# A change to a kernel

A Trainium2 kernel in raw Bass. Each change is traced through the code before it is run; then its result is given, and at the end why.

## The inputs

From the reference program:

~~~python
kernel_name = 'mk_conv_preact_d4_conv_nchw16_r2_c6fa05'
~~~

The reference program's inputs, by name, type and shape:

~~~text
x: float32 [8, 16, 112, 112]
L0_conv_w_qkv: float32 [48, 16]
L0_conv_w_proj: float32 [16, 16]
L0_conv_b_proj: float32 [16]
L0_conv_rel_pos_h: float32 [7, 1]
L0_conv_rel_pos_w: float32 [7, 1]
L1_conv_weight: float32 [16, 144]
L2_conv_W: float32 [4, 4, 48, 48, 3, 3]
L2_conv_b: float32 [4, 4, 48]
L3_conv_weight_int8: float32 [16, 16, 3, 3]
L3_conv_scale_weight: float32 [16]
L3_conv_bias: float32 [16]
~~~

## The kernel

This version passes the check below. Parts that the changes do not touch are left out, as marked.

~~~python
import numpy as np
import concourse.bass as bass
from concourse import mybir
from contextlib import ExitStack
FP32 = mybir.dt.float32
BF16 = mybir.dt.bfloat16
ALU = mybir.AluOpType
ACT = mybir.ActivationFunctionType
AX = mybir.AxisListType
B, CH, H, W = 8, 16, 112, 112
PW = 4
WPX = PW * PW
BLK = 8
BROWS = H // 4
XW = W // 2
BP = BLK * CH
WROWS = BROWS // PW
CHUNK = PW * XW
NWIN = XW // PW
SUBS = 2
SW = NWIN // SUBS
NSUB = WROWS * SUBS
G = H // 2
HG = G // 2
XP = W + 2
EPS = 1e-5
COLS, ROWS = 4, 4
RIGHT, UP, DOWN = 0, 1, 2
NQ = 4
QG = G // NQ
QX = W // NQ
QN = QG * QX
BG = QG // 2
BX = W // 2
def swapped(strip, half):
    return (strip + 2 * half) % NQ
def cell_outs(col, row):
    if col == COLS - 1:
        return [RIGHT] if row == ROWS - 1 else [DOWN]
    return {0: [DOWN, RIGHT], ROWS - 1: [UP, RIGHT]}.get(row, [DOWN, UP, RIGHT])
def has_pair(col, row):
    return col > 0
def has_single(col, row):
    return col == 0 or 0 < row < ROWS - 1
CELLS = [(c, r) for c in range(COLS) for r in range(ROWS)]
LAST = (COLS - 1, ROWS - 1)
HALF_OF = {(0, 0): 1, (0, 1): 0, (0, 2): 1, (1, 0): 2, (1, 1): 0, (2, 0): 1, (2, 1): 0, (3, 0): 1, (3, 1): 0}
INPUT = ("input", 2)
def out_place(col, row, out):
    if out == RIGHT:
        return ("pair", row, 0)
    if out == UP:
        return ("pair", row - 1, 1)
    return ("half", HALF_OF[col, row]) if (col, row) in HALF_OF else ("pair", 3, 1)
def in_places(col, row):
    if col == 0:
        return [INPUT if row == 0 else out_place(0, row - 1, DOWN)]
    got = [("pair", row, 0), ("pair", row, 1)]
    return got + ([out_place(col, row - 1, DOWN)] if has_single(col, row) else [])
def single_place(col, row):
    return in_places(col, row)[-1]
def strips_of(col, row, u):
    return (u, u + 2) if has_single(col, row) else (2 * u, 2 * u + 1)
ORDER = """
# ... lines 65 to 69 left out
def unit(text):
    return (int(text[0]), int(text[1])), "RUD".index(text[2]), int(text[3])
def units(text):
    return [unit(t) for t in text.split()]
UNITS = units(ORDER)
UNITS_F = [unit(t) for t in ORDER.split() if t[4:] != "*"]
UNITS_L = [unit(t) for t in ORDER.split() if t[4:] == "*"]
NF, NB, NL = len(UNITS_F), len(UNITS), len(UNITS_L)
NS = NF + (B - 1) * NB + NL
def units_in(m):
    return (UNITS_F if m < 0 else UNITS_L if m == B - 1 else UNITS) if isinstance(m, int) else UNITS
def starts(m, k):
    done = units_in(m)
    return done[k][0] not in [cell for cell, _, _ in done[:k]]
def unit_base(m):
    return 0 if isinstance(m, int) and m < 0 else m * NB + NF
def n_dmas(key):
    return 2 if key[0] == "pair" else 6
# ... lines 88 to 90 left out
    def wrote(m, what, key):
        n[key] = n.get(key, 0) + n_dmas(key)
        need[m, what] = [(key, n[key])]
# ... lines 94 to 103 left out
HALOS = count_halos()
def halo_values(m, what):
    if isinstance(m, int):
        return [(key, 16 * v) for key, v in HALOS[m, what]]
    got = []
    for (key, v), (_, v1) in zip(HALOS[0, what], HALOS[1, what]):
        for j in range(B - 2):
            assert (key, v + j * (v1 - v)) in HALOS[j, what]
        got.append((key, m * (16 * (v1 - v)) + 16 * v))
    return got
PE_FIRST = {0: [("qkv", 0, 0), ("conv1", 0, 0), ("conv1", 1, 0), ("mean2", 0, 0), ("var2", 0, 0), ("qkv", 1, 0)],
# ... lines 115 to 120 left out
PE_MID = {0: [("qkv", 1, 0)], 4: [("proj", 0, 0), ("qkv", 2, 0)], 12: [("proj", 1, 0)], 13: [("qkv", 3, 0)],
# ... lines 122 to 126 left out
PE_BEFORE = {0: [("qkv", 1, 0)], 4: [("proj", 0, 0), ("qkv", 2, 0)], 12: [("proj", 1, 0)], 13: [("qkv", 3, 0)],
# ... lines 128 to 131 left out
ACT_FIRST = {0: [("qkv", 0, 0), ("halo", 1, 0), ("exp", 0, 0), ("qkv", 1, 0), ("exp", 1, 0)], 2: [("exp", 2, 0)],
# ... lines 133 to 137 left out
ACT_MID = {0: [("qkv", 1, 0), ("exp", 1, 0)], 3: [("exp", 2, 0)], 5: [("qkv", 2, 0)], 6: [("exp", 3, 0)],
# ... lines 139 to 142 left out
ACT_BEFORE = {0: [("qkv", 1, 0), ("exp", 1, 0)], 3: [("exp", 2, 0)], 5: [("qkv", 2, 0)], 6: [("exp", 3, 0)],
# ... lines 144 to 147 left out
SP_FIRST = {0: [("xb", 1), ("input", 0)], 30: [("xa", 2)], 38: [("conv1", 1)], 40: [("xb", 2)],
            47: [("input", 1)]}
SP_MID = {49: [("x3", -1), ("xa", 2)], 59: [("conv1", 1)], 62: [("xb", 2)], 65: [("input", 1)]}
SP_BEFORE = {49: [("x3", -1)], 59: [("conv1", 1)], 65: [("input", 1)]}
SP_LATE = {49: [("x3", -1)]}
SP_LAST = {4: [("last", 0)], 13: [("last", 1)], NL - 2: [("last", 2)]}
VEC_FIRST = {}
VEC_MID = {("w", 4): "31D1 00D0 00D1 23R0",
           ("s", 7): "01D0 01D1 01R0 01U0 01U1",
           ("w", 6): "02U0 02U1 01R1 02D0 10D0 02D1 02R0"}
FINISH_AT = ("s", 10)
MOVE_AT_FIRST, MOVE_AT = ("s", 2), ("w", 13)
VEC_LATE = """22U0 22D0 22D1 30D0 22R0 22R1 23U0 31D0 31D1 00D0 00D1 23R0 32D1 00R1 01D0 01D1 01R0 01U0 01R1 02D0
10D0 02D1 02R0 02R1 10R0 10R1 03U0 11U0 11D1 11R0 11R1 03R0 12D0 12R0 12R1 13U1"""
VEC_LAST = """22D1 30D1 31D0 31D1 23R1 32D1"""
SHARED_FIRST, SHARED_MID = [[u for text in at.values() for u in units(text)] for at in (VEC_FIRST, VEC_MID)]
SHARED_LATE, SHARED_LAST = units(VEC_LATE), units(VEC_LAST)
def shared_in(m):
    return {-1: SHARED_FIRST, B - 2: SHARED_LATE, B - 1: SHARED_LAST}.get(m, SHARED_MID) if isinstance(m, int) else SHARED_MID
def n_shared(m, end):
    return sum(done in shared_in(m) for done in units_in(m)[:end])
def vec_value(m, k):
    ahead, per = n_shared(-1, NF), len(SHARED_MID)
    if not isinstance(m, int):
        return m * per + ahead + n_shared(m, k + 1)
    if m < 0:
        return n_shared(m, k + 1)
    return ahead + min(m, B - 2) * per + (n_shared(B - 2, NB) if m == B - 1 else 0) + n_shared(m, k + 1)
def sides(m, first, mid, before, late={}, last={}):
    return {-1: first, B - 3: before, B - 2: late, B - 1: last}.get(m, mid) if isinstance(m, int) else mid
W_PAIR, W_SINGLE, _n = {}, {}, 0
for _c in CELLS:
    for _o in cell_outs(*_c):
        for _has, _at in ((has_pair, W_PAIR), (has_single, W_SINGLE)):
            if _has(*_c):
                _at[_c, _o] = _n
                _n += 3 * 32
W_ALL = _n
def conv_block(nc, xa, xs, wqkv, wproj, bproj, rel_bias, w1, wc, bc, w3, sw3, b3, g_all, ident, out):
    ctx = ExitStack()
    with ctx:
        def sb(name, shape, dt=FP32):
            return ctx.enter_context(nc.sbuf_tensor(name, shape, dt))
        def sem(name):
            return ctx.enter_context(nc.semaphore(name))
        x3_dram = nc.dram_tensor("x3_scratch", [B, 128, QG * W], FP32, kind="Internal").ap()
        P = [sb(f"pair{r}", [128, G, XP]) for r in range(ROWS)]
        S = [sb(f"half{k}", [128, HG, XP]) for k in range(3)]
        X2 = sb("stream2", [128, QG, W])
        X1 = sb("stream1", [128, QG, W])
        w_all = sb("w_cells", [128, W_ALL])
        w_c1 = sb("w_conv1", [128, 3 * 32])
        b_cell = sb("b_cells", [128, 3 * len(CELLS)])
        wq_sb = sb("w_qkv_sb", [BP, 3, BP])
        wp_sb = sb("w_proj_sb", [BP, 2, 2, 128])
        bp_sb = sb("b_proj_sb", [BP, 1])
        relb = sb("rel_bias_sb", [BP, WPX * WPX])
        ga = sb("g_all_sb", [128, 128])
        minus_half = sb("minus_half", [128, B])
        XA = sb("x_block", [BP, BROWS * XW])
        XB = sb("stream0", [128, QG, W])
        QKV = sb("qkv", [BP, 2, 3, CHUNK])
        E = sb("scores", [BP, 2, SW, WPX * WPX])
        mx = sb("score_max", [BP, SW * WPX])
        den = sb("softmax_sum", [BP, SW * WPX])
        att = sb("att", [BP, 3, CHUNK])
        st0 = sb("stats0", [BP, NQ, 6])
        st1 = sb("stats1", [BP, NQ, 6])
        st2 = sb("stats2", [128, NQ, 6])
        st3 = sb("stats3", [128, NQ, 6])
        mv0 = sb("meanvar0", [BP, 2])
        mv1 = sb("meanvar1", [BP, 2])
        mv2 = sb("meanvar2", [128, 2])
        cur3 = sb("meanvar3", [128, 4])
        all3 = sb("meanvar3_all", [128, 4, B])
        nm0 = sb("norm0", [BP, 4])
        nm1 = sb("norm1", [128, 4])
        nm2 = sb("norm2", [128, 4])
        nm3 = sb("norm3", [128, 4, B])
        dev1 = sb("deviation1", [BP, 1])
        eye_sb = sb("identity", [BP, BP])
        eye = eye_sb[:]
        ones = sb("ones", [128, 128])
        warm = sb("warm", [128, B])
        ext = sb("extremes", [128, 2, B])
        amx = sb("extreme", [128, 1])
        prmF = sb("prm_last", [128, 2, 2])
        scF = sb("scale_last", [128, 8])
        swF = sb("sw_last", [128, 2])
        conv_ps = ctx.enter_context(nc.psum_tensor("conv_banks", [128, 4, 512], FP32))
        side_ps = ctx.enter_context(nc.psum_tensor("side_banks", [128, 3, 512], FP32))
        stat_ps = ctx.enter_context(nc.psum_tensor("stat_bank", [128, 512], FP32))
        relw = E[:, 0, 0, :]
        def stat(k):
            return stat_ps[:, CHUNK + 16 * k:CHUNK + 16 * (k + 1)]
        proj_ps = stat_ps[:, 0:CHUNK]
        E_LEN = SW * WPX * WPX
        spare = [P[r][:].rearrange("p g x -> p (g x)") for r in range(2)]
        first_chunk_E = [E[:].rearrange("p s w a -> p (s w a)").rearrange("p (b n) -> p b n", b=WPX)] + [
            spare[r][0:BP, 0:2 * E_LEN].rearrange("p (b n) -> p b n", b=WPX) for r in range(2)]
        first_xn = [spare[0][0:BP, 2 * E_LEN + h * CHUNK:2 * E_LEN + (h + 1) * CHUNK] for h in range(2)]
        first_den = spare[0][0:BP, 2 * E_LEN + 2 * CHUNK:2 * E_LEN + 3 * CHUNK]
        first_rel = spare[0][0:BP, 2 * E_LEN + 3 * CHUNK:2 * E_LEN + 3 * CHUNK + WPX * WPX]
        at_max = 2 * E_LEN + 3 * CHUNK + WPX * WPX
        first_max = spare[0][0:BP, at_max:at_max + E_LEN // 2].rearrange("p (b n) -> p b n", b=WPX // 2)
        first_dens = [first_den, spare[0][0:BP, at_max + E_LEN // 2:at_max + E_LEN // 2 + CHUNK]]
        def first_E(j):
            lo = j % SUBS * SW * WPX
            return first_chunk_E[j // SUBS % 3][:, :, lo:lo + SW * WPX]
        def row_max(m):
            return m[:].unsqueeze(2).to_broadcast([BP, SW * WPX, WPX])
        def first_sum(kind, k):
            return conv_ps[0:BP, 2 * (kind == "num") + k % 2, 0:CHUNK]
        flat = [t[:].rearrange("p g x -> p (g x)") for t in (*P, *S)]
        XF = [flat[t][:, 0:G * W] for t in range(2)]
        VF = flat[2]
        Q = [flat[3].bitcast(BF16)[:, t * G * XP:(t + 1) * G * XP].rearrange("p (g x) -> p g x", g=G)
             for t in range(2)]
        QH = [flat[4 + t].bitcast(BF16).rearrange("p (g x) -> p g x", g=G) for t in range(2)]
        w3f = w_all[:, 0:12 * 128]
        w3b = w_all[:, 12 * 128:18 * 128].bitcast(BF16)
        amax_each = E[:].rearrange("p s w a -> p (s w a)")[:, 0:128]
        amax_ps = stat_ps[:, 0:128]
        consts_in = sem("consts_in")
        ga_in = sem("ga_in")
        zeroed = sem("zeroed")
        half_set = sem("half_set")
        warmed = sem("warmed")
        relb_ready = sem("relb_ready")
        x_in = sem("x_in")
        xb_in = sem("xb_in")
        w_in = sem("w_in")
        conv_done = sem("conv_done")
        relu_done = sem("relu_done")
        vec_relu_done = sem("vec_relu_done")
        added = sem("added")
        finished = sem("finished")
        conv1_done = sem("conv1_done")
        added1 = sem("added1")
        moved = sem("moved")
        side_chain = sem("side_chain")
        conv1_chain = sem("conv1_chain")
        main_chain = sem("main_chain")
        held = sem("held")
        sp_held = sem("sp_held")
        pe_held = sem("pe_held")
# ... lines 294 to 298 left out
        qkv_ready = sem("qkv_ready")
        scores_ready = sem("scores_ready")
        exp_done = sem("exp_done")
        att_ready = sem("att_ready")
        first_chain = sem("first_chain")
        first_max_ready = sem("first_max_ready")
# ... lines 305 to 330 left out
        out_stored = sem("out_stored")
        def wait_halos(eng, m, what, kinds=("pair", "half", "input")):
            for key, value in halo_values(m, what):
                if key[0] in kinds:
                    eng.wait_ge(halo[key], value)
        def unit_banks(k):
            return 2 * (k % 2)
        def unit_operands(k, cell, o, u, quarters):
# ... lines 339 to 342 left out
            for q in quarters:
                at = slice(32 * q, 32 * q + 32)
                top = BG * (q // 2)
                cols = slice(1 + BX * (q % 2), 1 + BX * (q % 2 + 1))
                b_ap = b_cell[at, bias:bias + 1]
                if key[0] == "half" and far:
                    for h in range(2):
                        yield (S[key[1]][64 * h:64 * h + 32, QG * u + top:QG * u + top + BG, cols],
                               conv_ps[at, n + h, 0:QN].rearrange("p (g j) -> p g j", j=BX), b_ap)
                    continue
                if key[0] == "half":
                    dst = S[key[1]][64 * u:64 * u + 32, :, cols].rearrange("p (b g) j -> p b g j", b=2
                                                                           )[:, :, top:top + BG]
                else:
                    own = P[key[1]][32 * key[2]:32 * key[2] + 32, :, cols]
                    if far:
                        dst = own.rearrange("p (b g) j -> p b g j", b=2)[:, :, QG * u + top:QG * u + top + BG]
                    else:
                        dst = own[:, HG * u:HG * (u + 1), :].rearrange("p (b g) j -> p b g j", b=2)[:, :, top:top + BG]
                yield dst, conv_ps[at, n:n + 2, 0:QN].rearrange("p b (g j) -> p b g j", j=BX), b_ap
        def send_side(eng, key, at):
            T, s = S[key[1]], halo[key]
            eng.dma_start(T[at + 32:at + 48, 1:HG], T[at + 16:at + 32, 0:HG - 1]).then_inc(s, 16)
            eng.dma_start(T[at + 48:at + 64, 0:HG - 1], T[at:at + 16, 1:HG]).then_inc(s, 16)
        def send_seam(eng, key, way):
            T, s = S[key[1]], halo[key]
            if way == 0:
                eng.dma_start(T[96:112, 0], T[16:32, HG - 1]).then_inc(s, 16)
            else:
                eng.dma_start(T[48:64, HG - 1], T[64:80, 0]).then_inc(s, 16)
        def send_half(eng, key):
            T, s = S[key[1]], halo[key]
            for at in (0, 64):
                send_side(eng, key, at)
            send_seam(eng, key, 0)
            send_seam(eng, key, 1)
        block = ctx.enter_context(nc.Block())
        @block.sync
        def _(sp):
            def load_x(i):
                if not (isinstance(i, int) and i == 0):
                    sp.wait_ge(xn_ready, i * WROWS)
                sp.dma_start(XA[:], xa[i]).then_inc(x_in, 16)
            def load_xb(i):
                if not (isinstance(i, int) and i == 0):
                    sp.wait_ge(added1, i * NQ)
                sp.dma_start(XB[:].rearrange("p g w -> p (g w)"), xs[i]).then_inc(xb_in, 16)
            def send_pair(key):
                T, own, s = P[key[1]], 32 * key[2], halo[key]
                at = 64 + own
                sp.dma_start(T[at:at + 16, 1:G], T[own + 16:own + 32, 0:G - 1]).then_inc(s, 16)
                sp.dma_start(T[at + 16:at + 32, 0:G - 1], T[own:own + 16, 1:G]).then_inc(s, 16)
            def send_input(i, which):
                sp.wait_ge(c_ready, i * 2 * NQ + (which + 1) * NQ)
                if isinstance(i, int) and i == 0:
                    send_side(sp, INPUT, 0)
                    send_seam(sp, INPUT, 0)
                else:
                    send_half(sp, INPUT)
            def side_step(m, kind, d):
# ... lines 403 to 413 left out
                elif kind == "last":
                    rows = 1 if d < 2 else 2
                    sp.wait_ge(conv_done, unit_base(m) + 1 + max(
                        k for k, (cell, _, _) in enumerate(units_in(m)) if cell[1] < rows))
                    if d == 0:
                        sp.sem_inc(sp_held, 1)
                        sp.wait_ge(x3_stored, (B - 1) * 16)
                    if d < 2:
# ... lines 422 to 425 left out
            def store_x3(i):
                sp.wait_ge(finished, i + 1)
                sp.dma_start(x3_dram[i], X2[:].rearrange("p g w -> p (g w)")).then_inc(x3_stored, 16)
            def load_last(t, first, end):
                for i in range(first, end):
                    o = 32 * (i % 4)
                    sp.dma_start(XF[t][o:o + 32].rearrange("p (q n) -> p q n", q=NQ),
                                 x3_dram[i].rearrange("(q p) n -> p q n", q=NQ)).then_inc(xf_in[t], 16)
            def body(m):
                for k, (cell, o, u) in enumerate(units_in(m)):
                    for kind, d in sides(m, SP_FIRST, SP_MID, SP_BEFORE, SP_LATE, SP_LAST).get(k, []):
                        side_step(m, kind, d)
                    if u == 1 and cell != LAST:
                        sp.wait_ge(relu_done, unit_base(m) + k + 1)
                        vec = [units_in(m).index((cell, o, h)) for h in range(2) if (cell, o, h) in shared_in(m)]
                        if vec:
                            sp.sem_inc(sp_held, 1)
                            sp.wait_ge(vec_relu_done, vec_value(m, vec[-1]))
                        key = out_place(*cell, o)
                        send_half(sp, key) if key[0] == "half" else send_pair(key)
# ... lines 446 to 454 left out
            load_x(1)
            sp.wait_ge(zeroed, N_ZERO)
            send_input(0, 0)
            body(-1)
# ... lines 459 to 469 left out
            def send_q(t, h):
                sp.wait_ge(q_ready, t * NQ + (HG // 14 + 1 if h == 0 else NQ))
                lo, hi = h * HG, (h + 1) * HG
                top, bot = max(lo, 1), min(hi, G - 1)
                for o in range(0, 128, 32):
                    sp.dma_start(QH[t][o:o + 16, top:hi, :], Q[t][o + 16:o + 32, top - 1:hi - 1, :]
                                 ).then_inc(q_halo[t][h], 16)
                    sp.dma_start(QH[t][o + 16:o + 32, lo:bot, :], Q[t][o:o + 16, lo + 1:bot + 1, :]
                                 ).then_inc(q_halo[t][h], 16)
            def store_out(n):
                first, end = OUT_PARTS[n]
                t = first // 14
                sp.wait_ge(summed, end)
                at = slice(4 * (first - 14 * t) * W, 4 * (end - 14 * t) * W)
                sp.dma_start(out[t][:, at], XF[t][:, at]).then_inc(out_stored, 16)
            send_q(0, 1)
            store_out(0)
            send_q(1, 0)
            store_out(1)
            send_q(1, 1)
            for n in range(2, len(OUT_PARTS)):
                store_out(n)
            sp.wait_ge(out_stored, len(OUT_PARTS) * 16)
        @block.gpsimd
        def _(pool):
            pool.memset(ones[:], 1.0).then_inc(ones_set, 1)
            pool.memset(minus_half[:], -0.5).then_inc(half_set, 1)
            pool.wait_ge(half_set, 1)
            def clear(ap, counted, n):
                if n:
                    pool.wait_ge(counted, n)
                pool.memset(ap, 0.0).then_inc(counted, 1)
                return n + 1
            def rstd(i, k, nm, n):
                p = nm.shape[0]
                s = norm_sems[k]
                pool.wait_ge(s["base_ready"], i + 1)
                nc.gpsimd.tensor_tensor(nm[:, 2], nm[:, 1], minus_half[0:p, 0:n],
                                        ALU.pow).then_inc(s["rstd_done"], 1)
            def rstd_of(i, k):
                rstd(i, k, (nm0, nm1, nm2)[k][:].rearrange("p (k n) -> p k n", n=1), 1)
            rstd_of(0, 0)
            n = 0
            for T in (P[2], P[3], *S, P[0], P[1]):
                rows = T.shape[1]
                if T is P[0]:
                    pool.wait_ge(first_num_done, WROWS - 1)
                    pool.wait_ge(att_ready, NSUB)
                n = clear(T[:, :, 0:XP:XP - 1], zeroed, n)
                for at, g in (((32, 0), (96, rows - 1)) if rows == HG else
                              ((64, 0), (96, 0), (64, rows - 1), (96, rows - 1))):
                    n = clear(T[at:at + 32, g, 1:XP - 1], zeroed, n)
            pool.wait_ge(zeroed, n)
            assert n == N_ZERO
            rstd_of(0, 1)
            rstd_of(1, 0)
            for b in range(B - 2):
                rstd_of(b, 2)
                rstd_of(b + 1, 1)
                rstd_of(b + 2, 0)
            rstd_of(B - 2, 2)
            rstd_of(B - 1, 1)
            rstd_of(B - 1, 2)
            pool.wait_ge(conv_done, NS - 2)
            n = 0
            for t in range(2):
                n = clear(QH[t][:, :, 0:XP:XP - 1], q_zeroed, n)
                for g in (0, G - 1):
                    n = clear(QH[t][:, g, 1:XP - 1], q_zeroed, n)
            pool.wait_ge(added, B)
            for t in range(2):
                n = clear(Q[t][:, :, 0:XP:XP - 1], q_zeroed, n)
            pool.wait_ge(q_zeroed, n)
            rstd(0, 3, nm3[:], B)
        @block.scalar
        def _(act):
            def first_halo(which):
                X, nm = ((XB, nm1), (X1, nm2))[which]
                act.wait_ge(norm_sems[1 + which]["norm_ready"], 1)
                for q in range(2, NQ):
                    lo = QG * (q % 2)
                    for xh in range(2):
                        at = slice(32 * swapped(q, xh), 32 * swapped(q, xh) + 32)
                        done = nc.scalar.activation(
                            S[INPUT[1]][64:96, lo:lo + QG, 1 + BX * xh:1 + BX * (xh + 1)],
# ... lines 555 to 559 left out
            def side_step(m, kind, k):
# ... lines 561 to 563 left out
                elif kind == "qkv":
# ... lines 565 to 568 left out
                    else:
                        act.wait_ge(att_ready, i * NSUB + SUBS * max(k - 1, 0))
                    nc.scalar.activation(QKV[:, k % 2], side_ps[0:BP, :, 0:CHUNK], ACT.Copy
                                         ).then_inc(qkv_ready, 1)
                else:
                    act.wait_ge(scores_ready, i * NSUB + k + 1)
                    e = first_E(k) if isinstance(m, int) and m == -2 else E[:, k % 2]
                    nc.scalar.activation(e, e, ACT.Exp).then_inc(exp_done, 1)
            def empty(m, k, cell, o, u):
# ... lines 578 to 590 left out
            def body(m):
                for k, (cell, o, u) in enumerate(units_in(m)):
                    for kind, j, d in sides(m, ACT_FIRST, ACT_MID, ACT_BEFORE).get(k, []):
                        side_step(m + d, kind, j)
                    empty(m, k, cell, o, u)
# ... lines 596 to 600 left out
            for k in range(WROWS):
                for s in range(SUBS):
                    side_step(-2, "exp", SUBS * k + s)
                if k and k + 1 < WROWS:
                    side_step(-2, "qkv", k + 1)
            act.wait_ge(zeroed, N_ZERO)
            first_halo(0)
            body(-1)
# ... lines 609 to 613 left out
            def scale_in(t, c):
                if t:
                    act.wait_ge(q_ready, c + 1)
                nc.scalar.activation(VF[:, c * 14 * W:(c + 1) * 14 * W], XF[t][:, c * 14 * W:(c + 1) * 14 * W],
                                     ACT.Identity, bias=scF[:, 4 + t:5 + t], scale=scF[:, 2 + t:3 + t]
                                     ).then_inc(v_ready, 1)
# ... lines 620 to 632 left out
        def _(pe):
            def mean_step(i, k, mv, gmat, p, n=1):
                s = norm_sems[k]
                pe.wait_ge(s["meanvar_ready"], i + 1)
                nc.tensor.matmul(stat(k)[0:p, 0:n], gmat, mv[:, 0:n], start=True, stop=True).then_inc(s["mean_done"], 1)
            def var_step(i, k, mv, gmat, p, n=1):
                s = norm_sems[k]
                pe.wait_ge(s["spread_ready"], i + 1)
                nc.tensor.matmul(stat(k)[0:p, 0:2 * n], gmat, mv[:, 0:2 * n], start=True, stop=True
                                 ).then_inc(s["var_done"], 1)
            def conv1(i, attending, half):
# ... lines 644 to 646 left out
                else:
                    pe.wait_ge(added1, i * NQ + 1)
                pe.sem_inc(pe_held, 1)
                for kx in range(3):
                    for q in range(NQ):
                        for h in range(2):
                            at = slice(64 * h, 64 * h + 64)
                            xh = int(q // 2 != h)
                            top = QG * (swapped(q, xh) % 2) + BG * half
                            rhs = S[INPUT[1]][at, top:top + BG, BX * xh + kx:BX * (xh + 1) + kx]
                            done = nc.tensor.matmul(side_ps[32 * q:32 * q + 32, (2 * half + xh) % 3, 0:QN],
                                                    w_c1[at, 32 * kx:32 * kx + 32], rhs, start=kx == 0, stop=kx == 2)
                done.then_inc(conv1_done, 1)
            def side_step(m, kind, k):
                i = m + 2
                if kind == "mean0":
                    if not (isinstance(i, int) and i == 0):
                        pe.wait_ge(norm_sems[1]["spread_ready"], i)
                        pe.sem_inc(pe_held, 1)
                    mean_step(i, 0, mv0, ga[:], BP)
                elif kind == "var0":
                    if not (isinstance(i, int) and i == 0):
                        pe.wait_ge(norm_sems[1]["base_ready"], i)
                        pe.sem_inc(pe_held, 1)
                    var_step(i, 0, mv0, ga[:], BP)
                elif kind == "mean1":
# ... lines 673 to 691 left out
                else:
                    pe.wait_ge(att_ready, i * NSUB + SUBS * (k + 1))
                    if not (isinstance(i, int) and i == 0 and k == 0):
                        pe.wait_ge(x1_ready, i * WROWS + k)
# ... lines 696 to 701 left out
            def conv_unit(m, k, cell, o, u, first):
# ... lines 703 to 732 left out
                if single and (first or not has_pair(*cell)):
                    pe.sem_inc(pe_held, 1)
                T = S[single_place(*cell)[1]] if single else None
                for kx in range(3) if single else []:
# ... lines 737 to 745 left out
            def body(m):
                for k, (cell, o, u) in enumerate(units_in(m)):
                    for kind, j, d in sides(m, PE_FIRST, PE_MID, PE_BEFORE).get(k, []):
                        side_step(m + d, kind, j)
                    if cell == (0, 0) and starts(m, k):
                        wait_halos(pe, m, "input")
                    conv_unit(m, k, cell, o, u, starts(m, k)).then_inc(conv_done, 1)
            def first_sums(kind, k, done_sem):
                e = first_chunk_E[k % 3]
                for b in range(WPX):
                    done = nc.tensor.matmul(first_sum(kind, k), eye, e[:, b], start=b == 0, stop=b == WPX - 1)
                done.then_inc(done_sem, 1)
            def first_num(k):
                pe.wait_ge(first_weighted, k + 1)
                if k >= 2:
                    pe.wait_ge(att_ready, SUBS * (k - 1))
                first_sums("num", k, first_num_done)
            pe.wait_ge(ga_in, 16)
# ... lines 764 to 768 left out
            for k in range(WROWS):
# ... lines 770 to 772 left out
                if k >= 2 and not last:
                    side_step(-2, "proj", k - 2)
                pe.wait_ge(exp_done, SUBS * (k + 1))
                if k >= 2:
                    pe.wait_ge(att_ready, SUBS * (k - 1))
                first_sums("den", k, first_den_done)
                if k + 2 < WROWS:
# ... lines 780 to 787 left out
            side_step(-1, "var0", 0)
            pe.wait_ge(zeroed, N_ZERO)
            pe.wait_ge(w_in, 16)
            body(-1)
# ... lines 792 to 802 left out
            for s in range(28):
# ... lines 804 to 811 left out
                for q in range(9 if alone else 6):
# ... lines 813 to 815 left out
                    T = QH[t] if kind and not alone else Q[t]
# ... lines 817 to 822 left out
        def _(dve):
            class Chain:
                def __init__(self, s, per_image):
                    self.s, self.per, self.n, self.i = s, per_image, 0, 0
                def start(self, i):
                    self.i, self.n = i, 0
                def inc(self, ins):
                    self.n += 1
                    return ins.then_inc(self.s, 1)
                def wait(self):
                    dve.wait_ge(self.s, self.i * self.per + self.n)
                def hold(self):
                    self.wait()
                    dve.sem_inc(held, 1)
                def end(self):
                    assert self.n == self.per, self.n
# ... lines 839 to 843 left out
            def centre(i, k, ch, mv, dev, n=1):
                s = norm_sems[k]
                p = mv.shape[0]
                dve.wait_ge(s["mean_done"], i + 1)
                ch.inc(nc.vector.tensor_tensor(dev, mv[:, 0:n], stat(k)[0:p, 0:n], ALU.subtract))
                ch.wait()
                ch.inc(nc.vector.tensor_tensor(dev, dev, dev, ALU.mult))
                ch.wait()
                nc.vector.tensor_tensor(mv[:, n:2 * n], mv[:, n:2 * n], dev, ALU.add).then_inc(s["spread_ready"], 1)
            def spread(i, k, ch, nm, n=1):
                s = norm_sems[k]
                po = nm.shape[0]
                dve.wait_ge(s["var_done"], i + 1)
                ch.inc(nc.vector.tensor_copy(nm[:, 0:n], stat(k)[0:po, 0:n]))
                nc.vector.tensor_scalar(nm[:, n:2 * n], stat(k)[0:po, n:2 * n], EPS, None, ALU.add
                                        ).then_inc(s["base_ready"], 1)
                dve.wait_ge(s["rstd_done"], i + 1)
                ch.wait()
                nc.vector.scalar_tensor_tensor(nm[:, 3 * n:4 * n], nm[:, 0:n], -1.0, nm[:, 2 * n:3 * n],
                                               ALU.mult, ALU.mult).then_inc(s["norm_ready"], 1)
            def norm(i, k, ch, mv, dev, nm, n=1):
                centre(i, k, ch, mv, dev, n)
                spread(i, k, ch, nm, n)
            def block_stats(k, rows, st, mv, ch):
                for c in range(NQ):
                    ch.inc(nc.vector.bn_stats(st[:, c, :], rows[:, c * QN:(c + 1) * QN]))
                ch.hold()
                nc.vector.bn_aggr(mv[:], st[:].rearrange("p c k -> p (c k)")).then_inc(norm_sems[k]["meanvar_ready"], 1)
            def normalise_chunk(i, k):
                if k == 0:
                    dve.wait_ge(norm_sems[0]["norm_ready"], i + 1)
                    dve.sem_inc(held, 1)
                dve.wait_ge(proj_done, i * WROWS + max(k - 2, 0))
                nc.vector.tensor_scalar(att[:, k % 3], XA[:, k * CHUNK:(k + 1) * CHUNK], nm0[:, 2:3], nm0[:, 3:4],
                                        ALU.mult, ALU.add).then_inc(xn_ready, 1)
            def normalise_stream(n, nm, i, last_read=None):
                X = (XB, X1)[n - 1]
                dve.wait_ge(norm_sems[n]["norm_ready"], i + 1)
                if n == 1 and last_read is not None:
                    dve.sem_inc(held, 1)
                    dve.wait_ge(conv_done, last_read)
                alone = not (isinstance(i, int) and i == 0)
# ... lines 886 to 894 left out
            def empty(m, mine):
                for cell, o, u in mine:
                    k = units_in(m).index((cell, o, u))
                    dve.wait_ge(conv_done, unit_base(m) + k + 1)
                    for dst, src, b_ap in unit_operands(k, cell, o, u, range(2, NQ)):
                        done = nc.vector.tensor_scalar(dst, src, b_ap, 0.0, ALU.add, ALU.max)
                    done.then_inc(vec_relu_done, 1)
            def products(i, j, ch, e):
                k, s = divmod(j, SUBS)
                if s == 0:
                    dve.wait_ge(qkv_ready, i * WROWS + k + 1)
                lo, hi = s * SW * WPX, (s + 1) * SW * WPX
                shape = [BP, SW, WPX, WPX]
                q = QKV[:, k % 2, 0, lo:hi].rearrange("p (w a) -> p w a", a=WPX).unsqueeze(3).to_broadcast(shape)
                key = QKV[:, k % 2, 1, lo:hi].rearrange("p (w a) -> p w a", a=WPX).unsqueeze(2).to_broadcast(shape)
                e4 = e.rearrange("p w (a b) -> p w a b", a=WPX)
                ch.inc(nc.vector.tensor_tensor(e4, q, key, ALU.mult))
                ch.wait()
                ch.inc(nc.vector.tensor_tensor(e, e, relb[:].unsqueeze(1).to_broadcast([BP, SW, WPX * WPX]), ALU.add))
                ch.wait()
            def scores(i, j, ch, e, m):
                ea = e.rearrange("p w (a b) -> p (w a) b", a=WPX)
                products(i, j, ch, e)
                dve.wait_ge(scores_ready, i * NSUB + j)
                ch.inc(nc.vector.tensor_reduce(m[:], ea, AX.X, ALU.max))
                ch.wait()
                nc.vector.tensor_tensor(ea, ea, row_max(m), ALU.subtract).then_inc(scores_ready, 1)
            def weigh(i, j):
                k, s = divmod(j, SUBS)
                lo, hi = s * SW * WPX, (s + 1) * SW * WPX
                e = E[:, j % 2]
                ea = e.rearrange("p w (a b) -> p (w a) b", a=WPX)
                e4 = e.rearrange("p w (a b) -> p w a b", a=WPX)
                v = QKV[:, k % 2, 2, lo:hi].rearrange("p (w a) -> p w a", a=WPX).unsqueeze(2).to_broadcast([BP, SW, WPX, WPX])
                dve.wait_ge(att_ready, i * NSUB + j)
                dve.wait_ge(exp_done, i * NSUB + j + 1)
                side.inc(nc.vector.tensor_reduce(den[:], ea, AX.X, ALU.add))
                side.wait()
                side.inc(nc.vector.tensor_tensor(e4, e4, v, ALU.mult))
                side.inc(nc.vector.reciprocal(den[:], den[:]))
                side.wait()
                side.inc(nc.vector.tensor_reduce(mx[:], ea, AX.X, ALU.add))
                side.wait()
                nc.vector.tensor_tensor(att[:, k % 3, lo:hi], mx[:], den[:], ALU.mult).then_inc(att_ready, 1)
            def residual(i, k):
                dve.wait_ge(proj_done, i * WROWS + k + 1)
                if k == 0:
                    dve.sem_inc(held, 1)
                    dve.wait_ge(xb_in, (i + 1) * 16)
                rows = XB[:].rearrange("p g w -> p (g w)")[:, k * CHUNK:(k + 1) * CHUNK]
                nc.vector.scalar_tensor_tensor(rows, proj_ps, bp_sb[:, 0:1], rows, ALU.add, ALU.add
                                               ).then_inc(x1_ready, 1)
            def stream_stats(ch, X, st):
                rows = X[:].rearrange("p g w -> p (g w)")
                for c in range(NQ):
                    ch.inc(nc.vector.bn_stats(st[:, c, :], rows[:, c * QN:(c + 1) * QN]))
            def first_normalise(k):
                if k == 0:
                    dve.wait_ge(norm_sems[0]["norm_ready"], 1)
                    dve.sem_inc(held, 1)
                if k >= 2:
                    dve.wait_ge(qkv_done, k - 1)
                nc.vector.tensor_scalar(first_xn[k % 2], XA[:, k * CHUNK:(k + 1) * CHUNK], nm0[:, 2:3], nm0[:, 3:4],
                                        ALU.mult, ALU.add).then_inc(xn_ready, 1)
            def first_scores(k):
                if k >= 3:
                    dve.wait_ge(first_num_done, k - 2)
                dve.wait_ge(qkv_ready, k + 1)
                for s in range(SUBS):
                    j = SUBS * k + s
                    e = first_E(j)
                    lo, hi = s * SW * WPX, (s + 1) * SW * WPX
                    shape = [BP, WPX, SW, WPX]
                    q = QKV[:, k % 2, 0, lo:hi].rearrange("p (w a) -> p w a", a=WPX).unsqueeze(1).to_broadcast(shape)
                    key = QKV[:, k % 2, 1, lo:hi].rearrange("p (w b) -> p b w", b=WPX).unsqueeze(3).to_broadcast(shape)
                    rel = first_rel.rearrange("p (b a) -> p b a", b=WPX).unsqueeze(2).to_broadcast(shape)
                    e4 = e.rearrange("p b (w a) -> p b w a", a=WPX)
                    first.inc(nc.vector.tensor_tensor(e4, q, key, ALU.mult))
                    first.wait()
                    first.inc(nc.vector.tensor_tensor(e4, e4, rel, ALU.add))
                    first.wait()
                    first.inc(nc.vector.tensor_tensor(first_max, e[:, 0:8], e[:, 8:16], ALU.max))
                    first.wait()
                    for n in (4, 2):
                        first.inc(nc.vector.tensor_tensor(first_max[:, 0:n], first_max[:, 0:n], first_max[:, n:2 * n],
                                                          ALU.max))
                        first.wait()
                    dve.wait_ge(scores_ready, j)
                    first.inc(nc.vector.tensor_tensor(mx[:], first_max[:, 0], first_max[:, 1], ALU.max))
                    first.wait()
                    nc.vector.tensor_tensor(e, e, mx[:].unsqueeze(1).to_broadcast([BP, WPX, SW * WPX]), ALU.subtract
                                            ).then_inc(scores_ready, 1)
            def first_weigh(k):
                e4 = first_chunk_E[k % 3].rearrange("p b (w a) -> p b w a", a=WPX)
                v = QKV[:, k % 2, 2, :].rearrange("p (w b) -> p b w", b=WPX).unsqueeze(3).to_broadcast(
                    [BP, WPX, SUBS * SW, WPX])
                dve.wait_ge(first_den_done, k + 1)
                nc.vector.tensor_tensor(e4, e4, v, ALU.mult).then_inc(first_weighted, 1)
            def first_invert(k):
                if k >= 2:
                    dve.wait_ge(att_ready, SUBS * (k - 1))
                dve.wait_ge(first_den_done, k + 1)
                first.inc(nc.vector.reciprocal(first_dens[k % 2], first_sum("den", k)))
            def first_apply(k):
                last = k == WROWS - 1
                if not last:
                    dve.wait_ge(first_num_done, k + 1)
                first.wait()
                if k >= 3:
                    dve.wait_ge(proj_done, k - 2)
                num = first_chunk_E[k % 3][:, 0] if last else first_sum("num", k)
                nc.vector.tensor_tensor(att[:, k % 3], num, first_dens[k % 2], ALU.mult).then_inc(att_ready, SUBS)
            def first_fold(k, n):
                dve.wait_ge(first_weighted, k + 1)
                first.wait()
                e = first_chunk_E[k % 3]
                first.inc(nc.vector.tensor_tensor(e[:, 0:n], e[:, 0:n], e[:, n:2 * n], ALU.add))
            def first_attention():
                first.start(0)
                dve.wait_ge(x_in, 16)
                block_stats(0, XA[:], st0, mv0, first)
                norm(0, 0, first, mv0, nm0[:, 3:4], nm0)
                dve.wait_ge(consts_in, N_CONST * 16)
                flip = "p (a b) -> p b a"
                nc.vector.tensor_tensor(first_rel.rearrange("p (b a) -> p b a", b=WPX), relb[:].rearrange(flip, b=WPX),
                                        relw.rearrange(flip, b=WPX), ALU.add).then_inc(relb_ready, 1)
                dve.wait_ge(relb_ready, 1)
                nc.vector.tensor_tensor(relb[:], relb[:], relw, ALU.add).then_inc(relb_ready, 1)
                dve.wait_ge(relb_ready, 2)
                first_normalise(0)
# ... lines 1025 to 1099 left out
            def finish(m, i):
                main_.start(i)
                dve.wait_ge(moved, i + 1)
                dve.sem_inc(held, 1)
                dve.wait_ge(relu_done, unit_base(m) + 1 + units_in(m).index((LAST, RIGHT, 1)))
                nc.vector.tensor_tensor(X2[:], P[3][:, 1:1 + QG, 1:W + 1], X2[:], ALU.add).then_inc(added, 1)
                dve.wait_ge(added, i + 1)
                stream_stats(main_, X2, st3)
                rows = X2[:].rearrange("p g w -> p (g w)")
                main_.inc(nc.vector.tensor_reduce(cur3[:, 2:3], rows, AX.X, ALU.max))
                nc.vector.tensor_reduce(cur3[:, 3:4], rows, AX.X, ALU.min).then_inc(finished, 1)
                main_.hold()
                main_.inc(nc.vector.bn_aggr(cur3[:, 0:2], st3[:].rearrange("p c k -> p (c k)")))
                main_.wait()
                dve.wait_ge(finished, i + 1)
                main_.inc(nc.vector.tensor_copy(all3[:, :, bass.ds(i, 1)], cur3[:].unsqueeze(2)))
                main_.end()
            def move_stream(i):
                if not (isinstance(i, int) and i == 0):
                    dve.wait_ge(x3_stored, i * 16)
                nc.vector.tensor_copy(X2[:, :, 0:BX], X1[:, :, 0:BX])
                for h in range(2):
                    done = nc.vector.tensor_copy(X2[64 * h:64 * h + 64, :, BX:W], X1[64 - 64 * h:128 - 64 * h, :, BX:W])
                done.then_inc(moved, 1)
            def other_work(m, at):
                early = isinstance(m, int) and m < 0
                empty(m, units((VEC_FIRST if early else VEC_MID).get(at, "")))
                if at == FINISH_AT and not early:
                    finish(m, m)
                if at == (MOVE_AT_FIRST if early else MOVE_AT):
                    move_stream(m + 1)
            def late_body(m):
                mine, end = shared_in(m), units_in(m).index((LAST, RIGHT, 1))
                before = [u for u in mine if m == B - 1 or units_in(m).index(u) < end]
                if m < B - 1:
                    add_conv1(m + 1)
                empty(m, before)
                finish(m, m)
                empty(m, mine[len(before):])
                if m < B - 1:
                    move_stream(m + 1)
            def body(m):
# ... lines 1142 to 1144 left out
                if early:
                    add_conv1(m + 1)
                scores(i, 0, side, E[:, 0], mx)
                other_work(m, ("s", 0))
                if not early:
                    add_conv1(m + 1)
                other_work(m, ("c1", 0))
                for j in range(NSUB):
                    if j % SUBS == 0 and j // SUBS + 1 < WROWS:
                        normalise_chunk(i, j // SUBS + 1)
                    if j + 1 < NSUB:
                        scores(i, j + 1, side, E[:, (j + 1) % 2], mx)
                        other_work(m, ("s", j + 1))
                    weigh(i, j)
                    other_work(m, ("w", j))
                    if j > SUBS and j % SUBS == 1:
                        residual(i, j // SUBS - 1)
                last_read = unit_base(m) + 1 + max(k for k, (cell, _, _) in enumerate(units_in(m)) if cell == (1, 1))
                more = not (isinstance(m, int) and m == B - 3)
                turn(i, side, last_read, more)
# ... lines 1165 to 1181 left out
            for k in range(2):
                last.inc(nc.vector.tensor_tensor(ext[:, k, :], all3[:, 2 + k, :], rstd3, ALU.mult))
            last.wait()
            for k in range(2):
                last.inc(nc.vector.tensor_tensor(ext[:, k, :], ext[:, k, :], shift3, ALU.add))
            last.wait()
            last.inc(nc.vector.scalar_tensor_tensor(ext[:, 0, :], ext[:, 1, :], -1.0, ext[:, 0, :], ALU.mult, ALU.max))
            last.wait()
            last.inc(nc.vector.tensor_reduce(amx[:], ext[:, 0, :], AX.X, ALU.max))
            last.wait()
            nc.vector.tensor_scalar(amax_each, eye, amx[:, 0:1], None, ALU.mult).then_inc(amax_ready, 1)
            for m in range(4):
                at = slice(32 * m, 32 * m + 32)
                last.inc(nc.vector.tensor_copy(prmF[at], nm3[at, 2:4, m:B:4]))
            dve.wait_ge(w3_in, 16)
            dve.wait_ge(conv_done, NS)
            nc.vector.tensor_copy(w3b, w3f).then_inc(w3_ready, 1)
            dve.wait_ge(amax_shared, 1)
            last.inc(nc.vector.tensor_reduce(scF[:, 0:1], amax_ps, AX.X, ALU.max))
            last.wait()
            last.inc(nc.vector.tensor_scalar(scF[:, 0:1], scF[:, 0:1], 2.0 ** -7, None, ALU.mult))
            last.wait()
            last.inc(nc.vector.reciprocal(scF[:, 1:2], scF[:, 0:1]))
            last.inc(nc.vector.tensor_tensor(scF[:, 6:7], scF[:, 0:1], swF[:, 0:1], ALU.mult))
            last.wait()
            last.inc(nc.vector.tensor_scalar(scF[:, 2:4], prmF[:, 0, :], scF[:, 1:2], None, ALU.mult))
            last.inc(nc.vector.tensor_scalar(scF[:, 4:6], prmF[:, 1, :], scF[:, 1:2], None, ALU.mult))
            last.wait()
            nc.vector.tensor_copy(scF[:, 7:8], scF[:, 6:7]).then_inc(scales_ready, 1)
            def quantise(t, c):
                v = VF[:, c * 14 * W:(c + 1) * 14 * W]
                dve.wait_ge(v_ready, t * NQ + c + 1)
                last.inc(nc.vector.tensor_scalar(v, v, 127.0, -127.0, ALU.min, ALU.max))
                last.wait()
                nc.vector.tensor_scalar(Q[t][:, 14 * c:14 * (c + 1), 1:W + 1], v.rearrange("p (g w) -> p g w", w=W),
                                        ROUND, ROUND, ALU.add, ALU.subtract).then_inc(q_ready, 1)
            dve.wait_ge(q_zeroed, N_QZERO)
            for c in range(NQ):
                quantise(0, c)
            for s in range(28):
                t, g = s // 14, 4 * (s % 14)
                xc = XF[t][:, g * W:(g + 4) * W]
                dve.wait_ge(scaled, s + 1)
                nc.vector.tensor_tensor(xc, conv_ps[:, s % 4, 0:4 * W], xc, ALU.add).then_inc(summed, 1)
                if s in SECOND_Q:
                    quantise(1, SECOND_Q.index(s))
N_CONST = 10
N_ZERO = 5 * ROWS + 3 * 3
N_QZERO = 8
Q_ALONE = 7
SECOND_Q = [1, 3, 5, 7]
OUT_PARTS = [(0, 4), (4, 9), (9, 14), (14, 19), (19, 24), (24, 28)]
ROUND = 1.5 * 2.0 ** 23
SIDE_CHAIN = 2 * (NQ + 3) + NSUB * 7
CONV1_CHAIN = NQ + 3
MAIN_CHAIN = NQ + 3
def _blocks(x):
    return np.ascontiguousarray(x.reshape(B, CH, NQ, BROWS, 2, XW).transpose(0, 4, 2, 1, 3, 5)).reshape(
        B, BP, BROWS * XW)
def _streams(x):
    nat = x.reshape(B, CH, NQ, QG, 2, W).transpose(0, 2, 4, 1, 3, 5)
    return np.concatenate([np.stack([nat[:, swapped(q, h)] for q in range(NQ)], 1)[..., BX * h:BX * (h + 1)]
                           for h in range(2)], -1).reshape(B, 128, QG * W)
def _stationary(w, out, chans, kx, kind):
    lhs = np.zeros((128, 32), w.dtype)
    for blk in range(8):
        half, grp, s = (blk // 4, blk // 2 % 2, blk % 2) if kind == "pair" else (blk // 2 % 2, 0, blk % 2)
        ri = (-1, 2)[s] if half else s
        ch = 16 * chans[grp]
        for ro in range(2):
            ky = ri - ro + 1
            if 0 <= ky < 3:
                lhs[16 * blk:16 * blk + 16, 16 * ro:16 * ro + 16] = w[16 * out:16 * out + 16, ch:ch + 16, ky, kx].T
    return lhs
def _arrays(a):
    f = np.float32
    x = a["x"]
    wqkv = np.zeros((BP, 3, BP), f)
    wproj = np.zeros((BP, 2, 2, 128), f)
    for k in range(BLK):
        s = slice(k * CH, (k + 1) * CH)
        for o in range(3):
            wqkv[s, o, s] = a["L0_conv_w_qkv"][o * CH:(o + 1) * CH].T
        for r in range(2):
            at = 32 * swapped(k % NQ, k // NQ) + 16 * r
            wproj[s, k // NQ, r, at:at + CH] = a["L0_conv_w_proj"].T
# ... lines 1268 to 1273 left out
    for kind, at in (("pair", W_PAIR), ("single", W_SINGLE)):
# ... lines 1275 to 1278 left out
    bc = np.tile(a["L2_conv_b"].reshape(len(CELLS) * 3, CH).T, (8, 1))
# ... lines 1280 to 1298 left out
    same = (group[:, None] == group[None, :]).astype(f)
    g_all = np.tile(same, (BLK, BLK)) / (2 * BLK)
    return {
        "xa": _blocks(x), "xs": _streams(x), "wqkv": wqkv, "wproj": wproj, "bproj": np.tile(a["L0_conv_b_proj"], BLK)[:, None],
        "rel_bias": rel, "w1": w1s, "wc": wc, "bc": bc, "w3": w3.reshape(128, -1),
        "sw3": np.tile(a["L3_conv_scale_weight"], 8)[:, None], "b3": np.tile(a["L3_conv_bias"], 8)[:, None],
# ... lines 1305 to 1307 left out
def kernel(**inputs):
# ... lines 1309 to 1314 left out
    args = [nc.dram_tensor(n, v.shape, mybir.dt.from_np(v.dtype), kind="ExternalInput").ap()
            for n, v in arrays.items()]
    args.append(nc.dram_tensor("out_dram", (2, 128, G * W), FP32, kind="ExternalOutput").ap())
# ... lines 1318 to 1322 left out
~~~

## The check

Each version is built for the chip and then run in the instruction-level simulator with its race detector on. The run must end, and the outputs must be finite and agree with the reference within bounds. A version can fail by a data race, a semaphore race, a deadlock, NaN or inf, wrong values, a read of memory that it has not written, or a refusal by the build. The simulator fills memory that was never written with NaN and refuses most reads of bytes that still belong to an earlier tile. The race detector takes semaphore waits and drains, with what follows from them, as order. Queue order serves between TensorE's matmuls and transposes, except in the row-tile case below; on another engine it does not order a compute instruction's write after an earlier compute instruction's read, whatever the distance. It also counts as data races, when nothing orders them, two engines on one PSUM bank and 32-partition quadrant, reads included; two matmuls from different row tiles of one tiling mode into one bank and quadrant; and two Pool instructions in which different Q7 cores both read or both write the same 16 partitions, the cores being counted from each operand's start partition. A wait on an engine's compute instruction covers its earlier compute instructions. Most reads of SBUF or PSUM bytes last written under another tensor's name are refused, padding included.

## Change 1, to the kernel above

~~~diff
--- before.py
+++ after.py
@@ -209,6 +209,7 @@
         QKV = sb("qkv", [BP, 2, 3, CHUNK])
         E = sb("scores", [BP, 2, SW, WPX * WPX])
         mx = sb("score_max", [BP, SW * WPX])
+        mx_odd = sb("score_max_odd", [BP, SW * WPX])
         den = sb("softmax_sum", [BP, SW * WPX])
         att = sb("att", [BP, 3, CHUNK])
         st0 = sb("stats0", [BP, NQ, 6])
@@ -251,6 +252,12 @@
         at_max = 2 * E_LEN + 3 * CHUNK + WPX * WPX
         first_max = spare[0][0:BP, at_max:at_max + E_LEN // 2].rearrange("p (b n) -> p b n", b=WPX // 2)
         first_dens = [first_den, spare[0][0:BP, at_max + E_LEN // 2:at_max + E_LEN // 2 + CHUNK]]
+        def first_row_max(j):
+            return (mx_odd if j % 2 else mx)[:]
+        def first_subtract(eng, j):
+            e = first_E(j)
+            top = first_row_max(j).unsqueeze(1).to_broadcast([BP, WPX, SW * WPX])
+            eng.tensor_tensor(e, e, top, ALU.subtract).then_inc(scores_ready, 1)
         def first_E(j):
             lo = j % SUBS * SW * WPX
             return first_chunk_E[j // SUBS % 3][:, :, lo:lo + SW * WPX]
@@ -513,6 +520,9 @@
             for T in (P[2], P[3], *S, P[0], P[1]):
                 rows = T.shape[1]
                 if T is P[0]:
+                    for j in range(POOL_SUBS):
+                        pool.wait_ge(first_max_ready, j + 1)
+                        first_subtract(nc.gpsimd, j)
                     pool.wait_ge(first_num_done, WROWS - 1)
                     pool.wait_ge(att_ready, NSUB)
                 n = clear(T[:, :, 0:XP:XP - 1], zeroed, n)
@@ -979,11 +989,15 @@
                         first.inc(nc.vector.tensor_tensor(first_max[:, 0:n], first_max[:, 0:n], first_max[:, n:2 * n],
                                                           ALU.max))
                         first.wait()
-                    dve.wait_ge(scores_ready, j)
-                    first.inc(nc.vector.tensor_tensor(mx[:], first_max[:, 0], first_max[:, 1], ALU.max))
-                    first.wait()
-                    nc.vector.tensor_tensor(e, e, mx[:].unsqueeze(1).to_broadcast([BP, WPX, SW * WPX]), ALU.subtract
-                                            ).then_inc(scores_ready, 1)
+                    if j >= 2:
+                        dve.wait_ge(scores_ready, j - 1)
+                    nc.vector.tensor_tensor(first_row_max(j), first_max[:, 0], first_max[:, 1], ALU.max
+                                            ).then_inc(first_max_ready, 1)
+                    if j >= POOL_SUBS:
+                        dve.wait_ge(scores_ready, j)
+                        dve.sem_inc(held, 1)
+                        dve.wait_ge(first_max_ready, j + 1)
+                        first_subtract(nc.vector, j)
             def first_weigh(k):
                 e4 = first_chunk_E[k % 3].rearrange("p b (w a) -> p b w a", a=WPX)
                 v = QKV[:, k % 2, 2, :].rearrange("p (w b) -> p b w", b=WPX).unsqueeze(3).to_broadcast(
@@ -1226,6 +1240,7 @@
                 if s in SECOND_Q:
                     quantise(1, SECOND_Q.index(s))
 N_CONST = 10
+POOL_SUBS = SUBS * (WROWS - 1)
 N_ZERO = 5 * ROWS + 3 * 3
 N_QZERO = 8
 Q_ALONE = 7
~~~

### Trace

1. Hunks in order.
- Hunk 1: new SBUF tensor `mx_odd`, `[BP, SW * WPX]` fp32.
- Hunk 2: `first_row_max(j)` picks `mx_odd` for odd j and `mx` for even j. `first_subtract(eng, j)` does `e = e - top` on `first_E(j)` and increments `scores_ready`.
- Hunk 3: Pool, ahead of clearing `P[0]`, runs `first_subtract(nc.gpsimd, j)` for j below `POOL_SUBS`, each behind `first_max_ready >= j + 1`.
- Hunk 4: in `first_scores`, the final max writes `first_row_max(j)` and increments `first_max_ready` instead of the `first` chain. `first.wait()` and `dve.wait_ge(scores_ready, j)` go, `scores_ready >= j - 1` comes in. DVE subtracts only for j >= `POOL_SUBS`.
- Hunk 5: `POOL_SUBS = SUBS * (WROWS - 1)`.

2. Numbers. BROWS = 28, WROWS = 7, NWIN = 14, SW = 7, NSUB = 14, POOL_SUBS = 12, SW*WPX = 112, E_LEN = 1792. Pool takes j = 0..11, DVE takes j = 12, 13. `mx_odd` adds 448 bytes per partition; growth is small, so no space sum. `first_max` is `[128, 8, 112]` in `P[0]`, one buffer for every j. `first_E` is defined after `first_subtract` but before any call.

3. Operands on Pool. `first_E(j)` lies in `E` (chunk 0), `P[0]` (chunk 1) or `P[1]` (chunk 2); `mx` and `mx_odd` are SBUF. None is PSUM, which the Trainium skill, "GPSIMD Engine Reference", says Pool cannot reach. All operands start at partition 0 and span 128, so core k handles partitions 16k..16k+15 in each subtract. Is `mx_odd` written before its first read? DVE writes it at j = 1 with `then_inc(first_max_ready, 1)`, value 2, and Pool waits `first_max_ready >= 2` at j = 1. That read is covered.

4. Pool neighbours. Ahead of the subtracts stand the clears of `P[2]`, `P[3]` and `S`, some starting at partitions 64, 96 or 32, so with shifted core numbering, but they touch other tensors than `E`, `P[0]`, `P[1]`, `mx`. After them come `pool.wait_ge(first_num_done, WROWS - 1)` and `pool.wait_ge(att_ready, NSUB)`. `att_ready` = 14 follows all exps, which follow `scores_ready`, so the clears of `P[0]` and `P[1]` at shifted partitions are ordered after every Pool subtract.

5. Can Pool block? `rstd_of(0, 0)` runs first and needs `base_ready` from `norm(0, 0, ...)`, which precedes `first_scores`. The clears wait only on `zeroed`, Pool's own counter. Pool j waits for DVE max j; DVE max j waits for `scores_ready >= j - 1`, that is Pool j - 2. No cycle among the printed lines. The order of calls in `first_attention` after `first_normalise(0)` is left out, as is any other use of `first_max_ready`.

6. Reuse of `mx` / `mx_odd`. j = 2 writes `mx` after `scores_ready >= 1`, Pool's subtract 0, the last reader of `mx`. j = 7 writes `mx_odd` after `scores_ready >= 6`, subtract 5 done. j = 12 writes `mx` after `>= 11`, subtract 10 done. j = 13 writes `mx_odd` after `>= 12`, subtract 11 done. Each overwrite has its wait.

7. `scores_ready` with two incrementers. Pool gives values 1..12. Each Pool increment j follows `first_max_ready >= j + 1`. DVE's first increment, j = 12, stands behind `dve.wait_ge(scores_ready, 12)`, and j = 13 behind `>= 13`. So 13 and 14 can come only from DVE, and ACT's `scores_ready >= k + 1` meets the subtract of k. Between Pool increments j - 1 and j there is queue order only, and a wait on an engine's compute instruction covers its earlier compute instructions. No semaphore fault is shown here.

8. The `first` chain count drops by one increment per j. `wait()` uses `self.n` with `i = 0`, so the values track. Whether `first.end()` asserts a fixed count is in left-out lines.

9. Data reaching Pool's subtract. `e` is last written by `tensor_tensor(e4, e4, rel, ALU.add)`, waited by `first.wait()` before the max chain, and `first_max_ready` comes from a later DVE instruction. Pool's read and write of `e` follow DVE's writes and its read `e[:, 0:8], e[:, 8:16]`. Reuse of the chunk at k >= 3 keeps `dve.wait_ge(first_num_done, k - 2)`.

10. The removed `first.wait()` after the final max. In the passing code it ordered two things: the read of `mx` by the subtract, and the read of `first_max[:, 0]`, `first_max[:, 1]` before the next j's write `tensor_tensor(first_max, e[:, 0:8], e[:, 8:16], ALU.max)`, which covers all 8 slices. After the change the final max of j increments only `first_max_ready`, and for j < 12 DVE does not wait on it. Does another wait order that read before the write in j + 1?

11. Trip j = 0 to j = 1, same call, k = 0. DVE sequence: final max 0 (reads `first_max[:, 0:2]`, increments `first_max_ready` to 1); then j = 1: mult on `first_E(1)`, `first.inc`, `first.wait()`; add, `first.inc`, `first.wait()`; then the write of `first_max`. The first `first.wait()` is a wait on the mult of j = 1, a DVE instruction issued after final max 0. The check states that a wait on an engine's compute instruction covers its earlier compute instructions. So final max 0 is complete once that wait passes, two instructions ahead of the write. The mult and add themselves touch `first_E(1)`, `QKV` and `first_rel`, at offsets 0..3583 or in `E`, and 4256..4511, while `first_max` starts at `at_max` = 3584 + 672 + 256 = 4512. No overlap. The same holds for j = 5 to 6 across calls and j = 11 to 12. The suspicion of step 10 closes on that `first.wait()`.

12. Adjacent halves. Pool subtract j works on columns `lo:lo + 112` of each of 16 slices while DVE works on j + 1 in the other 112 columns of the same chunk, or in the next chunk. The bytes are disjoint though interleaved. The Trainium skill, "SBUF — State Buffer", states that DVE and Pool share a port as an exclusive lock, which only delays one of them.

13. Later readers. `first_weigh(k)` writes chunk k after `first_den_done >= k + 1`; PE's den sum waits `exp_done >= SUBS * (k + 1)`, which follows both subtracts of k. The later `scores(i, 0, ..., mx)` waits `scores_ready >= i * NSUB` = 14 for i = 1 before writing `mx`. At j = 12, 13 DVE's own read of the max waits `first_max_ready >= j + 1`, 13 and 14. Values: the subtraction is the same fp32 operation on the same operands.

14. Weighing. No fault follows from the printed lines. The riskiest new access is the overwrite of `first_max` after the unchained final max, closed by the `first.wait()` after the next mult; next is the overwrite of `mx` under Pool's read, closed by `dve.wait_ge(scores_ready, j - 1)`. Open risks are the chain count in left-out lines and the handling of Pool's increments. The forecast is a pass.

Verdict before the run: it passes the check (chance of passing: 80 in 100).

### Result

The version failed with a data race.

~~~text
RaceCondition: Serialization hazard (Pool instruction with Q7 core 0 writing SBUF partitions 96-111 then Pool instruction with Q7 core 6 writing SBUF partitions 96-111): the earlier instruction is Pool instruction #27 and engine Pool is only synchronized with Pool instructions through #26 when the current instruction issues; two Q7 cores both reading, or both writing, the same 16 SBUF partitions at the same time can corrupt data and hang the Pool engine (seen on trn2 hardware). Make the Pool engine wait for the earlier instruction's completion before it issues the current one.
Earlier instruction:
I-1577 :  PL Memset wait:S[zeroed]>=18 out=[dt.float32@half2_set+309511:[[3192, 32], [1, 112]]] mode=Const constant=0  update:S[zeroed]++1
Current instruction:
I-1579 :  PL TensorTensor wait:S[first_max_ready]>=1 out=[dt.float32@scores_set:[[3584, 128], [224, 16], [1, 112]]] in=[dt.float32@scores_set:[[3584, 128], [224, 16], [1, 112]], dt.float32@score_max_set:[[112, 128], [0, 16], [1, 112]]] op=AluOpType.subtract  update:S[scores_ready]++1
~~~

## Trying a fix

The earlier instruction, Pool #27, is the `S[2]` memset at `(96, rows - 1)`: it waits `zeroed >= 18` and raises it to 19. Its operand starts at partition 96, so core 0 writes 96-111. The current one, `first_subtract(nc.gpsimd, 0)`, starts at partition 0, so core 6 writes 96-111. The hazard concerns partitions, whatever the tensor, so step 4's appeal to different tensors fails. The hunk 3 call of `first_subtract` set it off: its `first_max_ready >= 1` comes from DVE and leaves Pool synchronized only through #26. Required is a Pool wait on `zeroed >= n`; n is 5 + 5 + 3 * 3 = 19 there. One wait ahead of the loop suffices, since all the subtracts share one numbering. The next clear follows `att_ready` and `zeroed` waits, so no second printed place needs mending.

~~~diff
--- before.py
+++ after.py
@@ -521,4 +521,5 @@
                 rows = T.shape[1]
                 if T is P[0]:
+                    pool.wait_ge(zeroed, n)
                     for j in range(POOL_SUBS):
                         pool.wait_ge(first_max_ready, j + 1)
~~~

With `zeroed >= 19` met, every earlier shifted memset is complete before subtract 0. The wait adds no increment, no space and no cycle: all 19 increments come from Pool instructions already issued. Later shifted clears follow the subtracts through exp, `first_num_done` and `att_ready`. What remains is a fault the first one hid, in the two incrementers of `scores_ready` or in a left-out use of the chain; the printed waits make both unlikely. Chance of passing: 90 in 100.

The patched version passed the check.

The run confirms the cause and its wait: the patched version passed, not run on a chip, and no second fault appeared in the left-out chain or in `scores_ready`. `pool.wait_ge(zeroed, n)` cures the fault, because Pool waits for the `S[2]` clear to complete before subtract 0. It gives up only the overlap of that clear with the first subtract. The printed code shows no other place to mend.

## Why change 1 failed

The check's own text gives the rule: cores are counted from each operand's start partition, and two of them may not both read or both write the same 16 partitions unordered, whatever the tensors.

Before the change the next Pool instruction was the first clear of `P[0]`, whose own wait in `clear` covered the last clear of `S[2]`.

The message reports corruption and hangs on trn2. The Trainium skill, "GPSIMD Engine Reference", agrees that consecutive Pool instructions are no barrier.

The trace in hindsight. Step 4 reached the pair and dismissed it: the clears start "with shifted core numbering, but they touch other tensors than `E`, `P[0]`, `P[1]`, `mx`". It assumed that a Pool hazard needs shared bytes. The check's text counts two Pool instructions "in which different Q7 cores both read or both write the same 16 partitions", with no mention of tensors. The step then traced order only from the subtracts to the later clears, and not from the last earlier clear to the first subtract.

The printed `clear` puts `pool.wait_ge(counted, n)` ahead of each memset but the first and nothing after it. Reading that, and asking which wait stands between the last clear and the inserted loop, would have shown the gap that the patched version closes. Step 14's "No fault follows from the printed lines" is therefore false. The counts in steps 2, 6, 7 and 11 recount correctly.

To carry over. When a new Pool instruction is inserted into a chain of Pool instructions, compare its operands' start partitions with those of every Pool instruction that no wait yet orders with it, even on other tensors. Where the starts differ and both write (or both read) the same partitions, find a wait or an explicit drain that orders the later instruction after the earlier one's completion: a Pool drain between the two, or a wait on its own semaphore, on a later Pool compute instruction's, or through another engine, as `att_ready` does for the clears after the subtracts.
